# A change to a kernel

A Trainium2 kernel in Tile. Each change is traced through the code before it is run; then its result is given, and at the end why.

## The inputs

From the reference program:

~~~python
kernel_name = 'mk_macaron_d1_jaxref_r8_0da64a'
_drawn_inputs = setup_inputs
def setup_inputs(seed: int=0):
    np.random.seed(seed)
    _w = jnp.asarray
    def _L0_attn_setup():
        import jax, jax.numpy as jnp
        import numpy as np
        BATCH, SEQ, D_EMBED, N_HEADS, D_HEAD = (1, 256, 128, 16, 64)
        MASK_VAL = 10000000000.0
        key = jax.random.key(seed)
        ks = jax.random.split(key, 5)
        s = 1.0 / np.sqrt(D_EMBED).astype(np.float32)
        return {'x': jax.random.normal(ks[0], (BATCH, SEQ, D_EMBED), jnp.float32), 'W_Q': jax.random.normal(ks[1], (N_HEADS, D_HEAD, D_EMBED), jnp.float32) * s, 'W_K': jax.random.normal(ks[2], (N_HEADS, D_HEAD, D_EMBED), jnp.float32) * s, 'W_V': jax.random.normal(ks[3], (N_HEADS, D_HEAD, D_EMBED), jnp.float32) * s, 'W_O': jax.random.normal(ks[4], (N_HEADS, D_EMBED, D_HEAD), jnp.float32) * s}
    _L0_attn_in = _L0_attn_setup()
    def _L0_ffn_setup():
        import jax, jax.numpy as jnp
        import numpy as np
        NEG_INF = jnp.float32(-1000000000.0)
        def _router(x, Wr, br, top_k=2):
            logits = jnp.einsum('bsd,de->bse', x, Wr) + br
            _, top_idx = jax.lax.top_k(logits, top_k)
            num_experts = logits.shape[-1]
            mask = jnp.any(top_idx[..., None] == jnp.arange(num_experts), axis=-2)
            sparse_logits = jnp.where(mask, logits, NEG_INF)
            weights = jax.nn.softmax(sparse_logits, axis=-1)
            return (weights, top_idx, mask)
        key = jax.random.key(seed)
        ks = jax.random.split(key, 8)
        B, S, D, E, H = (4, 256, 128, 8, 512)
        sd = 1.0 / np.sqrt(D)
        sh = 1.0 / np.sqrt(H)
        x = jax.random.normal(ks[0], (B, S, D), dtype=jnp.float32)
        Wr = jax.random.normal(ks[1], (D, E), dtype=jnp.float32) * sd
        br = jnp.zeros((E,), dtype=jnp.float32)
        W1 = jax.random.normal(ks[2], (E, D, H), dtype=jnp.float32) * sd
        b1 = jnp.zeros((E, H), dtype=jnp.float32)
        W2 = jax.random.normal(ks[3], (E, H, D), dtype=jnp.float32) * sh
        b2 = jnp.zeros((E, D), dtype=jnp.float32)
        return {'x': x, 'Wr': Wr, 'br': br, 'W1': W1, 'b1': b1, 'W2': W2, 'b2': b2}
    _L0_ffn_in = _L0_ffn_setup()
    _d = {'L0_attn_x': _L0_attn_in['x'], 'L0_attn_W_Q': _L0_attn_in['W_Q'], 'L0_attn_W_K': _L0_attn_in['W_K'], 'L0_attn_W_V': _L0_attn_in['W_V'], 'L0_attn_W_O': _L0_attn_in['W_O'], 'L0_ffn_Wr': _L0_ffn_in['Wr'], 'L0_ffn_br': _L0_ffn_in['br'], 'L0_ffn_W1': _L0_ffn_in['W1'], 'L0_ffn_b1': _L0_ffn_in['b1'], 'L0_ffn_W2': _L0_ffn_in['W2'], 'L0_ffn_b2': _L0_ffn_in['b2']}
    _x0 = _d['L0_attn_x']
    _d['L0_attn_x'] = jax.random.normal(jax.random.fold_in(jax.random.key(seed), 1), (8, 512, 128), dtype=_x0.dtype)
    del _x0
    return _d
def setup_inputs(seed=0):
    import zlib
    import numpy as np
    out = dict(_drawn_inputs(seed))
    spreads = {'L0_ffn_br': (0.0, 0.1), 'L0_ffn_b1': (0.0, 0.1), 'L0_ffn_b2': (0.0, 0.1)}
    factors = {}
    for name, (base, spread) in spreads.items():
        noise = np.random.default_rng([zlib.crc32(name.encode()), seed]).standard_normal(out[name].shape)
        drawn = base * np.exp(spread * noise) if base else spread * noise
        out[name] = jnp.asarray(drawn.astype(out[name].dtype))
    for name, factor in factors.items():
        out[name] = (out[name] * factor).astype(out[name].dtype)
    return out
~~~

## The kernel

This version passes the check below. Parts that the changes do not touch are left out, as marked.

~~~python
from contextlib import ExitStack, contextmanager, nullcontext
import concourse.bass as bass
import concourse.tile as tile
from concourse import bass_isa, mybir
from concourse._compat import with_exitstack
F32 = mybir.dt.float32
F16 = mybir.dt.float16
BF = mybir.dt.bfloat16
I32 = mybir.dt.int32
AF = mybir.ActivationFunctionType
ALU = mybir.AluOpType
AX = mybir.AxisListType
PSUM = bass.MemoryType.PSUM
DRAM = bass.MemoryType.DRAM
NB, SEQ, D = 8, 512, 128
NH, DH = 16, 64
NE, HID = 8, 512
TS = SEQ // 128
WCOLS = 4 * HID
# ... lines 20 to 23 left out
FIRST, LAST = 0, NB - 1
# ... lines 25 to 28 left out
def drain(steps):
    for _ in steps:
        pass
class Kernel:
    def __init__(self, ctx, tc, a):
        self.ctx, self.tc, self.nc, self.a = ctx, tc, tc.nc, a
        self.groups = 0
        self.wdma = []
        self.pool_gate = None
        self.queued = {}
    def pool(self, name, bufs, **kw):
        return self.ctx.enter_context(self.tc.tile_pool(name=name, bufs=bufs, **kw))
    def constants(self):
# ... lines 42 to 47 stand in the diff
        nc.gpsimd.memset(maskf, 0.0)
        nc.gpsimd.affine_select(
            out=maskf, in_=maskf, pattern=[[-1, 128]], compare_op=ALU.is_ge,
            fill=-(2.0 ** 100), base=0, channel_multiplier=1,
        )
        self.mask = c.tile([128, 512], BF, name="mask")
# ... lines 54 to 61 left out
        self.lowb = c.tile([128, 128], BF, name="lowb")
        nc.vector.tensor_copy(self.lowb, low)
        self.onesb = c.tile([128, 128], BF, name="onesb")
        nc.vector.memset(self.onesb, 1.0)
        self.center = c.tile([128, 128], F32, name="center")
# ... lines 67 to 71 left out
        self.onesp = c.tile([1, 128], F32, name="onesp")
# ... lines 73 to 86 left out
        self.jf = c.tile([24, 64], F32, name="jf")
        nc.vector.tensor_copy(self.jf, ji)
        pi = c.tile([24, 1], I32, name="pi")
        nc.gpsimd.iota(pi, pattern=[[0, 1]], base=0, channel_multiplier=1)
        self.later = c.tile([24, 2], F32, name="later")
        for k in range(2):
            nc.vector.tensor_scalar(
                self.later[:, k : k + 1], pi, float(NE * (k + 1)), -1.0, ALU.is_ge, ALU.mult
            )
# ... lines 96 to 101 stand in the diff
        nc.vector.tensor_scalar(
            self.pick, self.jf[:, 0:NE], self.pf, 1.0 / D, ALU.is_equal, ALU.mult
        )
    def warm_up(self):
        ps = self.mtile([128, 2 * D], "ps_0")
        for _ in range(20):
            self.nc.tensor.matmul(ps, lhsT=self.zero[:, 0:D], rhs=self.zero, start=True, stop=True)
    def pools(self):
        self.small = self.pool("small", 4)
        self.mid = self.pool("mid", 2)
        self.xp = self.pool("x", 5)
        self.rowp = self.pool("rows", 7)
        self.pm = self.pool("pm", 2, space=PSUM)
        self.psS = self.pool("psS", 2, space=PSUM)
        self.psH = self.pool("psH", 1, space=PSUM)
        self.psZ = self.pool("psZ", 2, space=PSUM)
        self.pyf = self.pool("pyf", 1, space=PSUM)
        self.routep = self.pool("routep", 1)
        self.top = self.pool("top", 1)
        self.bx = self.pool("bx", 2)
# ... lines 122 to 128 stand in the diff
        self.A = self.c.tile([128, 2, NH, D], F16, name="A")
        self.wv = self.c.tile([128, 2, NH * DH], F16, name="wvs")
        self.wo = self.c.tile([128, 2, 8, D], F16, name="wos")
        self.room = {
            k: self.dram.tile([max(8 * len(p) + NE - 1 for p in v) * 128, 2 * D], F16, name="xs" + k)
            for k, v in ROOM.items()
        }
    def mtile(self, shape, name):
        return self.pm.tile(shape, F32, name=name, tag="m")
    def rtile(self, shape, name):
        if self.wide:
            return self.mtile(shape, name)
        return self.psH.tile(shape, F32, name=name, tag="h")
    def all_max(self, cols, name):
        ar = self.c.tile([128, cols.shape[1]], F32, name=name + "ar")
        self.nc.gpsimd.partition_all_reduce(ar, cols, 128, bass_isa.ReduceOp.max)
        return ar
    def powers(self, m, p, r):
        nc = self.nc
        nc.vector.tensor_scalar(m, m, 2.0 ** -100, None, ALU.max)
        nc.vector.tensor_scalar(
            p.bitcast(I32), m.bitcast(I32), 0x7F800000, None, ALU.bitwise_and
        )
        nc.vector.reciprocal(r, p)
    def split(self, hi, lo, w, scale):
        nc = self.nc
        nc.scalar.activation(hi, w, AF.Copy, scale=scale)
        nc.vector.scalar_tensor_tensor(lo, w, scale, hi, ALU.mult, ALU.subtract)
    def load_x(self, b, again=False):
        t = self.xp.tile([128, TS, D], F32, name="x")
        src = self.x2d[b] if again else self.a["x"][b].rearrange("(t p) d -> p t d", p=128)
        self.nc.sync.dma_start(out=t, in_=src)
        self.x[b] = t
    def load_weights(self, st):
        nc, a = self.nc, self.a
        w = {}
        w["wr"] = st.tile([128, NE], F32, name="wr")
        w["br"] = st.tile([1, NE], F32, name="br")
        w["b1"] = st.tile([3 * NE, HID], F32, name="b1")
        w["b2"] = st.tile([3 * NE, D], F32, name="b2")
        nc.sync.dma_start(out=w["wr"], in_=a["Wr"])
        nc.sync.dma_start(out=w["br"], in_=a["br"])
        nc.sync.dma_start(out=w["b1"], in_=a["b1"].unsqueeze(0).to_broadcast([3, NE, HID]))
# ... lines 172 to 186 stand in the diff
        w["wq"] = st.tile([DH, NH, D], F32, name="wq")
        w["wk"] = st.tile([DH, NH, D], F32, name="wk")
        nc.sync.dma_start(out=w["wq"], in_=a["WQ"].rearrange("a h e -> h a e"))
        nc.sync.dma_start(out=w["wk"], in_=a["WK"].rearrange("a h e -> h a e"))
    def load_last_weights(self, st, w):
        nc, a = self.nc, self.a
        w["wv"] = st.tile([128, NH * DH], F32, name="wv", tag="w10")
        w["wo"] = st.tile([128, 8, D], F32, name="wo", tag="w11")
        nc.sync.dma_start(out=w["wv"], in_=a["WV"])
        nc.sync.dma_start(out=w["wo"], in_=a["WO"].rearrange("(g p) e -> p g e", p=128))
    def maximum(self, out, src):
        self.nc.vector.tensor_reduce(out, src, AX.X, ALU.max, apply_absolute_value=True)
    def third(self, k, parts, w):
        nc = self.nc
        nc.scalar.copy(parts, w)
        if k < 2:
            nc.vector.scalar_tensor_tensor(
                w, parts, self.later[:, k : k + 1], w, ALU.mult, ALU.add
# ... lines 205 to 314 stand in the diff
                h = 4 * g + j
                nc.tensor.matmul(
# ... lines 317 to 327 stand in the diff
        r = c.tile([128, 3], F32, name="r_a")
        self.powers(ar[:, 0:3], p, r)
        self.rho = c.tile([128, 1], F32, name="rho")
# ... lines 331 to 338 left out
        nc.vector.tensor_scalar(self.u_a, p[:, 2:3], 2.0 ** -8, rr, ALU.mult, ALU.mult)
        nc.vector.tensor_scalar(self.u_a, self.u_a, rr, None, ALU.mult)
        self.u_o = c.tile([128, 1], F32, name="u_o")
# ... lines 342 to 352 stand in the diff
        with self.tc.high_priority(offset=1500) if self.urgent else nullcontext():
            st = self.small.tile([128, n, 6], F32, name=f"bst{n}", bufs=3 if n == TS else 1)
            mv = self.small.tile([128, n, 2], F32, name=f"bmv{n}", bufs=3 if n == TS else 1)
            for i, b in enumerate(seqs):
                for t in range(TS):
                    nc.vector.bn_stats(st[:, TS * i + t, :], self.x[b][:, t, :])
            for t in range(n):
                nc.vector.bn_aggr(mv[:, t, :], st[:, t, :])
            v, r, t2 = (
                self.small.tile([128, n], F32, name=f"{k}{n}", bufs=3 if n == TS else 1)
                for k in ("lnv", "lnr", "lnt")
            )
            g = nc.vector if self.early else g
            g.tensor_scalar(v, mv[:, :, 1], EPS, None, ALU.add)
            g.tensor_scalar(
                r.bitcast(I32), v.bitcast(I32), -0.5, float(0x5F3759DF), ALU.mult, ALU.add
            )
            for _ in range(3):
                g.tensor_tensor(t2, r, r, ALU.mult)
                g.tensor_tensor(t2, t2, v, ALU.mult)
                g.tensor_scalar(t2, t2, -0.5, 1.5, ALU.mult, ALU.add)
                g.tensor_tensor(r, r, t2, ALU.mult)
            if shift:
                g.tensor_tensor(t2, v, r, ALU.mult)
                g.tensor_tensor(mv[:, :, 0], mv[:, :, 0], t2, ALU.subtract)
                g.tensor_scalar(r, r, 4.0, None, ALU.mult)
            else:
                g.tensor_tensor(r, r, self.rho.to_broadcast([128, n]), ALU.mult)
        return {
            b: (mv[:, TS * i : TS * i + TS, 0:1], r[:, TS * i : TS * i + TS])
            for i, b in enumerate(seqs)
        }
    def norm(self, b, st):
        nc, x, g = self.nc, self.x[b], self.nc.gpsimd
        mean, r = st[b]
        with self.tc.high_priority(offset=1500) if self.urgent else nullcontext():
            xn = self.mid.tile([128, TS, D], F32, name="xn")
# ... lines 390 to 400 left out
    def enter(self, piece, i, b, st=None):
        nc = self.nc
        xn = self.norm(b, st or self.stats([b], shift=True))
        rows = self.rowp.tile([128, TS, 2, D], F16, name="rows")
        piece["rows"].append(rows)
        nc.scalar.copy(rows[:, :, 0, :], xn)
        e = nc.vector if self.early else nc.gpsimd
        e.tensor_tensor(rows[:, :, 1, :], xn, rows[:, :, 0, :], ALU.subtract)
        xt = self.mid.tile([128, TS, 2, D], F16, name="xrt", bufs=3)
        self.last_enter = nc.sync.dma_start_transpose(
            xt.rearrange("p t l d -> p (t l) d"), rows.rearrange("p t l d -> p (t l d)")
        ).ins
        piece["xrt", i] = xt
    def logits(self, piece, i, b):
        nc, xt = self.nc, piece["xrt", i]
        ps = self.rtile([128, TS, NE], "ps_r")
        for t in range(TS):
            for k, (wl, xl) in enumerate(((0, 0), (1, 0), (0, 1))):
                nc.tensor.matmul(
                    ps[:, t, :], lhsT=xt[:, t, xl, :], rhs=self.wr[:, wl, :],
                    start=(k == 0), stop=(k == 2),
                )
        nc.vector.tensor_scalar(
            piece["logits"][:, TS * i : TS * i + TS, :], ps, self.u_r, None, ALU.mult
        )
    def open_piece(self, seqs, name):
        T = TS * len(seqs)
        nblk = 2 * T + NE - 1
        lp = self.routep
        piece = {
            "seqs": seqs, "T": T, "nblk": nblk, "rows": [], "name": name,
            "logits": lp.tile([128, T, NE], F32, name="lg" + name),
# ... lines 433 to 435 left out
            "sel": lp.tile([3 * NE, nblk], BF, name="sel" + name),
# ... lines 437 to 441 left out
    def clear(self, k, first, last):
        r = self.room[k][first * 128 : last * 128, :].rearrange("(p r) c -> p r c", p=128)
        self.nc.sync.dma_start(
            out=r, in_=self.zero.unsqueeze(1).to_broadcast([128, last - first, 2 * D])
        )
    def behind(self, ins):
        return nullcontext() if ins is None else self.tc.issue_after(ins)
    def top_two(self, L, T):
        nc, tp = self.nc, self.top
        shape = [128, T, NE]
        r8 = self.r8.unsqueeze(1).to_broadcast(shape)
        m = [tp.tile([128, T], F32, name=f"tm{k}") for k in range(2)]
        oh = [tp.tile(shape, F32, name=f"oh{k}") for k in range(2)]
        v = tp.tile(shape, F32, name="tv")
        iv = tp.tile([128, T], F32, name="ti")
        src = L
        for k in range(2):
            nc.vector.tensor_reduce(m[k], src, AX.X, ALU.max)
            nc.vector.tensor_tensor(v, src, m[k].unsqueeze(2).to_broadcast(shape), ALU.is_equal)
            nc.vector.tensor_tensor(v, v, r8, ALU.mult)
            nc.vector.tensor_reduce(iv, v, AX.X, ALU.max)
            nc.vector.tensor_tensor(oh[k], r8, iv.unsqueeze(2).to_broadcast(shape), ALU.is_equal)
            if k == 0:
# ... lines 465 to 471 stand in the diff
        ex = tp.tile([128, 3, T], F32, name="ex")
        nc.vector.tensor_tensor(ex[:, 0, :], m[0], mm, ALU.subtract)
        nc.vector.tensor_tensor(ex[:, 1, :], m[1], mm, ALU.subtract)
        nc.vector.tensor_scalar(ex[:, 2, :], mm, -1.0, NEG, ALU.mult, ALU.add)
        nc.scalar.activation(ex, ex, AF.Exp)
        den = tp.tile([128, T], F32, name="tden")
# ... lines 478 to 498 stand in the diff
            pool, tag = ((self.psS, "s"), (self.psZ, "z"))[n // 2 % 2]
            hps = pool.tile([128, 512], F32, name="hps", tag=tag)
            for k, (wl, xl) in enumerate(PAIRS):
                nc.tensor.matmul(
                    hps, lhsT=w[:, wl * 512 + q * 128 : wl * 512 + q * 128 + 128],
                    rhs=xt[:, :, xl, :], start=(k == 0), stop=(k == 2),
                )
            h = self.bh.tile([128, 2, 512], F16, name="h")
            nc.scalar.activation(h[:, 0, :], hps, AF.Relu)
            nc.vector.scalar_tensor_tensor(
                h[:, 1, :], hps, 0.0, h[:, 0, :], ALU.max, ALU.subtract
            )
            return h
        count = 4 * NE
        h = {n: first(n) for n in range(2)}
        for n in range(count):
            if n + 2 < count:
                h[n + 2] = first(n + 2)
            e, q = divmod(n, 4)
            w = weights(e)
            if q == 0:
# ... lines 520 to 526 stand in the diff
            for t in range(TS):
                for k, (wl, hl) in enumerate(PAIRS):
                    c = 1024 + wl * 512 + q * 128
                    nc.tensor.matmul(
                        y[:, t, :], lhsT=h[n][:, hl, t * 128 : t * 128 + 128],
                        rhs=w[:, c : c + 128], start=False, stop=(q == 3 and k == 2 and t == TS - 1),
# ... lines 533 to 552 stand in the diff
                    i, before.name,
                    mybir.DependencyInfo(
                        mybir.DependencyClass.NoSync, mybir.DependencyReason.DATA
                    ),
                    reason="in_order",
                )
            self.queued[i.engine] = i
    def dispatch(self, piece):
        nc, tc = self.nc, self.tc
        T, nblk, L = piece["T"], piece["nblk"], piece["logits"]
        tp = self.top
        shape = [128, T, NE]
        m, oh, r8 = self.top_two(L, T)
        M = tp.tile([128, T + 1, NE], BF, name="tM")
        nc.vector.tensor_tensor(M[:, 0:T, :], oh[0], oh[1], ALU.add)
        nc.vector.memset(M[:, T, :], 0.0)
        yield
        ps = self.rtile([128, T + 1, NE], "ps_k")
        nc.tensor.matmul(ps, lhsT=self.lowb, rhs=M, start=True, stop=False)
# ... lines 572 to 581 left out
        wide = nb.unsqueeze(1).to_broadcast([128, NE, NE])
# ... lines 583 to 585 left out
        v = tp.tile(shape, F32, name="tv")
        R = tp.tile(shape, F32, name="tl2")
        nc.vector.tensor_tensor(R, ps[:, 0:T, :], base.unsqueeze(1).to_broadcast(shape), ALU.add)
        pf = tp.tile([128, T, 2], F32, name="pf")
        for k in range(2):
            nc.vector.tensor_tensor(v, oh[k], R, ALU.mult)
            nc.vector.tensor_reduce(pf[:, :, k], v, AX.X, ALU.add)
        nc.vector.tensor_copy(piece["pos"], pf)
        ti = tp.tile([128, NE, NE], F32, name="ttri2")
        nc.vector.tensor_tensor(ti, self.tri, wide, ALU.mult)
        incl = tp.tile([128, NE], F32, name="incl")
        nc.vector.tensor_reduce(incl, ti, AX.X, ALU.add)
        K = 3 * NE
        ge = tp.tile([K, nblk, NE], BF, name="ge")
        nc.vector.tensor_tensor(
            ge, self.jf[:, 0:nblk].unsqueeze(2).to_broadcast([K, nblk, NE]),
            incl[0:K, :].unsqueeze(1).to_broadcast([K, nblk, NE]), ALU.is_ge,
        )
        ef = tp.tile([K, nblk], F32, name="ef")
# ... lines 605 to 612 stand in the diff
        yield from self.dispatch(piece)
        yield
        group = f"scatter{self.groups}"
        self.groups += 1
        for t in range(T):
            for k in range(2):
                ins = nc.gpsimd.indirect_dma_start(
# ... lines 620 to 624 left out
                ins = ins.ins
                tc.declare_no_dep(ins, group=group, reason="the rows written are distinct")
                tc.add_to_no_dep_group(group, ins)
            yield
    def fetch(self, piece, j):
# ... lines 630 to 646 left out
        wt = self.bw.tile([128, WCOLS], F16, name="wt")
        ins = nc.sync.dma_start(
# ... lines 649 to 656 left out
        wt, xt, c = piece["wt", j], piece["xt", j // 4], j % 4 * 128
        hps = (self.psS if self.wide else self.psH).tile(
            [128, 4, 128], F32, name="hps", tag="s" if self.wide else "h"
        )
# ... lines 661 to 674 left out
    def blocks(self, piece):
        nc = self.nc
        nblk = piece["nblk"]
        drain(piece["send"])
# ... lines 679 to 711 left out
    def combine(self, piece, i, b, t):
        nc, x = self.nc, self.x[b]
        drain(piece["work"])
# ... lines 715 to 749 left out
        self.tp = self.pool("tp", 3)
    def attn_in(self, b):
        nc = self.nc
        xn = self.norm(b, self.stats([b], shift=False))
        rows = self.mid.tile([128, 2, TS, D], F16, name="arow")
        nc.scalar.copy(rows[:, 0], xn)
        e = nc.vector if self.early else nc.gpsimd
        last = e.tensor_tensor(rows[:, 1], xn, rows[:, 0], ALU.subtract)
        xt = self.ap.tile([128, 2, SEQ], F16, name="axt")
        nc.sync.dma_start_transpose(
            xt.rearrange("p l (t d) -> p (l t) d", d=128), rows.rearrange("p l t d -> p (l t d)")
        )
        return {"b": b, "xt": xt, "last": last.ins}
# ... lines 763 to 770 left out
        ps = self.mtile([128, 512], "ps_v")
# ... lines 772 to 777 left out
        ps = ps.rearrange("p (h d) -> p h d", d=DH)
# ... lines 779 to 782 left out
        ps = self.mtile([128, 512], "ps_y")
# ... lines 784 to 799 left out
        ps = self.psS.tile([128, 512], F32, name="ps_s", tag="s")
# ... lines 801 to 870 left out
    def attn_out(self, s, i):
        nc, b = self.nc, s["b"]
        ps = self.mtile([128, D], "ps_o")
        n = 0
        for half in range(2):
            for c in range(4):
                for wl, zl in PAIRS:
                    nc.tensor.matmul(
                        ps, lhsT=s["zT", half][:, i, zl * 4 + c, :],
# ... lines 880 to 884 left out
        nc.vector.scalar_tensor_tensor(
            x[:, i, :], ps, self.u_o, x[:, i, :], ALU.mult, ALU.add
# ... lines 887 to 889 left out
    def run(self):
        nc = self.nc
        self.early = True
        self.wide = True
# ... lines 894 to 896 left out
        p1 = [self.open_piece(s, f"a{i}") for i, s in enumerate(FFN1)]
        p2 = [self.open_piece(s, f"b{i}") for i, s in enumerate(FFN2)]
        where1 = {b: (p, i) for p in p1 for i, b in enumerate(p["seqs"])}
        where2 = {b: (p, i) for p in p2 for i, b in enumerate(p["seqs"])}
        where2[LAST] = None
# ... lines 902 to 942 stand in the diff
        for h in range(2):
            self.project(seqs[0], h)
        self.early = False
        self.wide = False
        N = NB * 8
        events, paced = [], []
        def at(t, f, *args):
            events.append((t, f, args))
        def pace(gen, units, t0, t1):
            paced.append([gen, units, t0, t1, 0])
        def tick(t):
            events.sort(key=lambda e: e[0])
            while events and events[0][0] <= t:
                _, f, args = events.pop(0)
# ... lines 957 to 971 left out
        def enter(p, i, b):
            with self.behind(self.pool_gate):
                self.enter(p, i, b)
# ... lines 975 to 1037 left out
        for i, b in enumerate(p2[2]["seqs"]):
            drain(self.finish(p2[2], i, b))
        for t in range(TS):
            self.attn_out(seqs[LAST], t)
        self.early = True
        ends["rows"].clear()
        self.enter(ends, 0, LAST)
        self.logits(ends, 0, LAST)
        wts = {}
        def fetched(e):
            if e not in wts:
                wts[e] = self.bw.tile([128, WCOLS], F16, name="wt")
                with self.behind(self.wdma[-1]):
                    nc.sync.dma_start(out=wts[e], in_=self.wd[e])
            return wts[e]
# ... lines 1053 to 1059 stand in the diff
        nc.sync.dma_start(
            out=self.a["out"][LAST].rearrange("(t p) d -> p t d", p=128), in_=self.x[LAST]
        )
@with_exitstack
def macaron(ctx: ExitStack, tc: tile.TileContext, a):
    Kernel(ctx, tc, a).run()
def kernel(**inputs):
    import numpy as np
    import concourse.bacc as bacc
    from concourse.bass_utils import run_bass_kernel_spmd
    i = {k: np.asarray(v) for k, v in inputs.items()}
    host = {
# ... lines 1072 to 1074 left out
        "WV": i["L0_attn_W_V"].reshape(NH * DH, D).T,
# ... lines 1076 to 1095 left out
~~~

## The check

Each version is built for the chip and then run in the instruction-level simulator with its race detector on. The run must end, and the outputs must be finite and agree with the reference within bounds. A version can fail by a data race, a semaphore race, a deadlock, NaN or inf, wrong values, a read of memory that it has not written, or a refusal by the build. The simulator fills memory that was never written with NaN and refuses most reads of bytes that still belong to an earlier tile. Tile gives a tile its slot at its first write; tiles of one tag take their slots in the order in which the code first writes them, while other ready work may be reordered; a deadlock over slots is found when the kernel is built.

## Change 1, to the kernel above

~~~diff
--- before.py
+++ after.py
@@ -42,6 +42,9 @@
         nc = self.nc
         c = self.pool("const", 1)
         self.c = c
+        self.lift = c.tile([128, 2], F32, name="lift")
+        nc.vector.memset(self.lift[:, 0:1], 2.0 ** 3)
+        nc.vector.memset(self.lift[:, 1:2], 2.0 ** 12)
         self.zero = c.tile([128, 2 * D], F16, name="zero")
         nc.vector.memset(self.zero, 0.0)
         maskf = c.tile([128, 128], F32, name="maskf")
@@ -96,6 +99,14 @@
         nc.vector.tensor_scalar(pi, pi, NE - 1, None, ALU.bitwise_and)
         self.pf = c.tile([24, 1], F32, name="pf")
         nc.vector.tensor_copy(self.pf, pi)
+        nc.vector.tensor_scalar(pi, pi, NE - 2, None, ALU.bitwise_and)
+        pe = c.tile([24, 1], F32, name="pe")
+        nc.vector.tensor_copy(pe, pi)
+        self.pair = c.tile([24, NE // 2], F32, name="pair")
+        nc.vector.tensor_scalar(
+            self.pair, self.jf[:, 0:NE].rearrange("p (g k) -> p g k", k=2)[:, :, 0], pe, None,
+            ALU.is_equal,
+        )
         self.one_hot = c.tile([3 * NE, NE], BF, name="one_hot")
         nc.vector.tensor_scalar(self.one_hot, self.jf[:, 0:NE], self.pf, None, ALU.is_equal)
         self.pick = c.tile([3 * NE, NE], BF, name="pick")
@@ -122,7 +133,7 @@
         self.bw = self.pool("bw", 5)
         self.bh = self.pool("bh", 4)
         self.by = self.pool("by", 2)
-        self.gp = self.pool("gp", 4)
+        self.gp = self.pool("gp", 3)
         self.dram = self.pool("dram", 1, space=DRAM)
         self.x = {}
         self.x2d = self.dram.tile([NB, 128, TS, D], F32, name="x2d")
@@ -172,15 +183,13 @@
         nc.sync.dma_start(out=w["b2"], in_=a["b2"].unsqueeze(0).to_broadcast([3, NE, D]))
         w["w1"] = [st.tile([128, 2, HID], F32, name=f"w1{g}", tag=f"w1{g}") for g in range(4)]
         w["w2"] = [st.tile([128, 2, 4, D], F32, name=f"w2{g}") for g in range(4)]
-        for g in range(4):
-            e = slice(2 * g, 2 * g + 2)
-            nc.sync.dma_start(out=w["w1"][g], in_=a["W1"][e].rearrange("e d h -> d e h"))
-        self.load_w2(w, 0)
+        self.load_pair(w, 0)
         return w
-    def load_w2(self, w, g):
-        self.nc.sync.dma_start(
-            out=w["w2"][g],
-            in_=self.a["W2"][2 * g : 2 * g + 2].rearrange("e (q p) d -> p e q d", p=128),
+    def load_pair(self, w, g):
+        nc, a, e = self.nc, self.a, slice(2 * g, 2 * g + 2)
+        nc.sync.dma_start(out=w["w1"][g], in_=a["W1"][e].rearrange("e d h -> d e h"))
+        nc.sync.dma_start(
+            out=w["w2"][g], in_=a["W2"][e].rearrange("e (q p) d -> p e q d", p=128)
         )
     def load_more_weights(self, st, w):
         nc, a = self.nc, self.a
@@ -205,110 +214,101 @@
             )
     def bound(self, out, junk, w):
         return self.nc.scalar.activation(junk, w, AF.Abs, accum_out=out).ins
-    def scale(self, cols, name, lift, p, s):
-        nc = self.nc
-        ar = self.all_max(cols, name)
-        m = self.c.tile([128, 1], F32, name=name + "m")
-        nc.vector.tensor_reduce(m, ar, AX.X, ALU.max)
-        self.powers(m, p, s)
-        nc.vector.tensor_scalar(s, s, lift, None, ALU.mult)
-    def weights(self, st, w, ends):
+    def first_steps(self, st, w, ends):
         nc, c = self.nc, self.c
         self.wd = self.dram.tile([NE, 128, WCOLS], F16, name="wd")
-        wst = [st.tile([128, 2, WCOLS], F16, name=f"wst{g}") for g in range(4)]
-        mx = st.tile([128, 9], F32, name="mx")
-        mxr = st.tile([128, 1], F32, name="mxr")
-        s = c.tile([128, 3], F32, name="s_f")
-        p = c.tile([128, 3], F32, name="p_f")
-        b1 = st.tile([3 * NE, HID], BF, name="b1s")
+        w["st"] = [st.tile([128, 2, WCOLS], F16, name=f"wst{g}") for g in range(4)]
+        w["b1s"] = st.tile([3 * NE, HID], BF, name="b1s")
+        w["b1m"] = st.tile([128, 1], F32, name="b1m")
+        w["hot"] = [c.tile([3 * NE, 2], BF, name=f"hot{g}") for g in range(4)]
         self.b2 = c.tile([3 * NE, D], BF, name="b2s")
-        b2 = st.tile([3 * NE, D], BF, name="b2p")
-        self.wr = c.tile([128, 2, NE], F16, name="wrs")
-        self.u_r = c.tile([128, 1], F32, name="u_r")
-        nc.vector.memset(mx[:, 4:5], 0.0)
-        self.maximum(mx[0:NE, 4:5], w["b1"][0:NE])
-        self.third(0, b1, w["b1"])
+        self.u_y = c.tile([128, 4], F32, name="u_y")
+        s_y = c.tile([128, 4], F32, name="s_y")
+        w["sy"] = s_y
+        nc.vector.memset(w["b1m"], 0.0)
+        self.maximum(w["b1m"][0:NE, :], w["b1"][0:NE])
+        self.third(0, w["b1s"], w["b1"])
         self.enter(ends, 0, FIRST)
         for g in range(1, 4):
-            self.load_w2(w, g)
-        nc.vector.tensor_scalar(mx[0:NE, 4:5], mx[0:NE, 4:5], 1.0 / D, None, ALU.mult)
-        ps_r = self.mtile([128, NE], "ps_wr")
-        nc.tensor.matmul(ps_r, lhsT=self.center, rhs=w["wr"], start=True, stop=False)
-        nc.tensor.matmul(ps_r, lhsT=self.onesp, rhs=w["br"], start=False, stop=True)
-        self.third(1, b1, w["b1"])
-        self.third(2, b1, w["b1"])
-        def w1_bound(g):
-            self.maximum(mx[:, g : g + 1], w["w1"][g].rearrange("p e h -> p (e h)"))
-        def w2_bound(g):
-            self.bound(
-                mx[:, 5 + g : 6 + g], wst[g][:, 0, 1024:2048],
-                w["w2"][g].rearrange("p e q d -> p (e q d)"),
-            )
-        where = [(self.psS, "s"), (self.psS, "s"), (self.psZ, "z"), (self.psZ, "z"),
-                 (self.psH, "h"), (self.pyf, "y"), (self.pm, "m"), (self.psZ, "z")]
+            self.load_pair(w, g)
+        self.third(1, w["b1s"], w["b1"])
+        ps = self.mtile([128, NE], "ps_wr")
+        nc.tensor.matmul(ps, lhsT=self.center, rhs=w["wr"], start=True, stop=False)
+        nc.tensor.matmul(ps, lhsT=self.onesp, rhs=w["br"], start=False, stop=True)
+        mx = st.tile([128, 2], F32, name="mxr")
+        self.maximum(mx[:, 0:1], ps)
+        nc.vector.tensor_scalar(mx[:, 1:2], w["b1m"], 1.0 / D, None, ALU.mult)
+        self.third(2, w["b1s"], w["b1"])
+        m = self.all_max(mx, "r")
+        w["b1m"] = m[:, 1:2]
+        p = c.tile([128, 1], F32, name="p_r")
+        s = c.tile([128, 1], F32, name="s_r")
+        self.powers(m[:, 0:1], p, s)
+        nc.vector.tensor_scalar(s, s, 2.0 ** 5, None, ALU.mult)
+        self.u_r = c.tile([128, 1], F32, name="u_r")
+        nc.vector.tensor_scalar(self.u_r, p, 2.0 ** -7, None, ALU.mult)
+        self.wr = c.tile([128, 2, NE], F16, name="wrs")
+        self.split(self.wr[:, 0, :], self.wr[:, 1, :], ps, s)
+    def pair_weights(self, st, w, g):
+        nc, c, wst = self.nc, self.c, w["st"][g]
+        mx = st.tile([128, 2], F32, name="mx", bufs=2)
+        self.maximum(mx[:, 0:1], w["w1"][g].rearrange("p e h -> p (e h)"))
+        self.bound(mx[:, 1:2], wst[:, 0, 1024:2048], w["w2"][g].rearrange("p e q d -> p (e q d)"))
+        yield
         w1c = []
-        def center(e):
-            pool, tag = where[e]
-            ps = pool.tile([128, HID], F32, name="ps_w1", tag=tag)
+        for k in range(2):
+            ps = self.mtile([128, HID], "ps_w1")
             nc.tensor.matmul(
-                ps, lhsT=self.center, rhs=w["w1"][e // 2][:, e % 2, :], start=True, stop=False
+                ps, lhsT=self.center, rhs=w["w1"][g][:, k, :], start=True, stop=False
             )
             nc.tensor.matmul(
-                ps, lhsT=self.pick[:, e : e + 1].to_broadcast([3 * NE, 128]), rhs=b1,
-                start=False, stop=True,
+                ps, lhsT=self.pick[:, 2 * g + k : 2 * g + k + 1].to_broadcast([3 * NE, 128]),
+                rhs=w["b1s"], start=False, stop=True,
             )
             w1c.append(ps)
-        def w1_split(e):
-            we = wst[e // 2][:, e % 2]
-            self.split(we[:, 0:512], we[:, 512:1024], w1c[e], s[:, 0:1])
-        def w2_split(e):
-            we = wst[e // 2][:, e % 2]
+        m = self.all_max(mx, f"f{g}")
+        nc.vector.tensor_tensor(m[:, 0:1], m[:, 0:1], w["b1m"], ALU.max)
+        p = c.tile([128, 2], F32, name=f"p_f{g}")
+        s = c.tile([128, 2], F32, name=f"s_f{g}")
+        self.powers(m, p, s)
+        nc.vector.tensor_tensor(s, s, self.lift, ALU.mult)
+        yield
+        for k in range(2):
+            self.split(wst[:, k, 0:512], wst[:, k, 512:1024], w1c[k], s[:, 0:1])
+            if k == 0:
+                s_y = w["sy"][:, g : g + 1]
+                nc.vector.tensor_scalar(s_y, s[:, 0:1], 4.0, s[:, 1:2], ALU.mult, ALU.mult)
+                nc.vector.tensor_scalar(
+                    w["hot"][g], self.one_hot[:, 2 * g : 2 * g + 2], s_y[0 : 3 * NE, :], None,
+                    ALU.mult,
+                )
+                nc.vector.tensor_scalar(
+                    self.u_y[:, g : g + 1], p[:, 0:1], 2.0 ** -18, p[:, 1:2], ALU.mult, ALU.mult
+                )
+            yield
+        for k in range(2):
             self.split(
-                we[:, 1024:1536], we[:, 1536:2048],
-                w["w2"][e // 2][:, e % 2].rearrange("p q d -> p (q d)"), s[:, 1:2],
-            )
-            if e % 2 == 1:
-                g = e // 2
+                wst[:, k, 1024:1536], wst[:, k, 1536:2048],
+                w["w2"][g][:, k].rearrange("p q d -> p (q d)"), s[:, 1:2],
+            )
+            if k == 1:
                 self.last_wd = nc.sync.dma_start(
-                    out=self.wd[2 * g : 2 * g + 2].rearrange("e p c -> p e c"), in_=wst[g]
+                    out=self.wd[2 * g : 2 * g + 2].rearrange("e p c -> p e c"), in_=wst
                 ).ins
-        w1_bound(0)
-        self.maximum(mxr, ps_r)
-        self.scale(mxr, "r", 2.0 ** 5, p[:, 2:3], s[:, 2:3])
-        self.split(self.wr[:, 0, :], self.wr[:, 1, :], ps_r, s[:, 2:3])
-        nc.vector.tensor_scalar(self.u_r, p[:, 2:3], 2.0 ** -7, None, ALU.mult)
-        for e in range(7):
-            center(e)
-            if e % 2 == 1:
-                w1_bound(e // 2 + 1)
-        for k in range(3):
-            self.third(k, b2, w["b2"])
-        self.scale(mx[:, 0:5], "f0", 2.0 ** 3, p[:, 0:1], s[:, 0:1])
-        w2_bound(0)
-        w2_bound(1)
-        self.logits(ends, 0, FIRST)
-        for e in range(3):
-            w1_split(e)
-        center(7)
-        w2_bound(2)
-        w1_split(3)
-        w2_bound(3)
-        self.scale(mx[:, 5:9], "f1", 2.0 ** 12, p[:, 1:2], s[:, 1:2])
-        for e in range(4, 8):
-            w1_split(e)
-        self.u_y = c.tile([128, 1], F32, name="u_y")
-        nc.vector.tensor_scalar(
-            self.u_y, p[:, 0:1], 2.0 ** -18, p[:, 1:2], ALU.mult, ALU.mult
-        )
-        s_y = c.tile([128, 1], F32, name="s_y")
-        nc.vector.tensor_scalar(s_y, s[:, 0:1], 4.0, s[:, 1:2], ALU.mult, ALU.mult)
-        nc.vector.tensor_scalar(self.b2, b2, s_y[0 : 3 * NE, :], None, ALU.mult)
-        w2_split(0)
-        return [wst[e // 2][:, e % 2] for e in range(NE)], w2_split
+            yield
+    def pairs_done(self, w):
+        nc, K = self.nc, 3 * NE
+        v = self.c.tile([K, 4], F32, name="syv")
+        nc.vector.tensor_tensor(v, self.pair, w["sy"][0:K, :], ALU.mult)
+        self.s_y = self.c.tile([K, 1], F32, name="sye")
+        nc.vector.tensor_reduce(self.s_y, v, AX.X, ALU.add)
+        self.hot = self.c.tile([K, NE], BF, name="hot")
+        nc.vector.tensor_scalar(self.hot, self.one_hot, self.s_y, None, ALU.mult)
     def attn_weights(self, st, w):
         nc, c = self.nc, self.c
         A = [st.tile([128, 8, D], F32, name="A32", tag=f"w1{2 + g}") for g in range(2)]
         mx = st.tile([128, 6], F32, name="mx2")
+        self.load_last_weights(st, w)
         for g in range(4):
             ps = self.mtile([128, 4, D], "ps_a")
             for j in range(4):
@@ -317,11 +317,15 @@
                     ps[:, j, :], lhsT=w["wk"][:, h, :], rhs=w["wq"][:, h, :], start=True, stop=True
                 )
             nc.scalar.copy(A[g // 2][:, g % 2 * 4 : g % 2 * 4 + 4, :], ps)
+            yield
         for g in range(4):
             Ag = A[g // 2][:, g % 2 * 4 : g % 2 * 4 + 4]
             self.maximum(mx[:, 2 + g : 3 + g], Ag.rearrange("p h d -> p (h d)"))
+            if g % 2 == 1:
+                yield
         self.maximum(mx[:, 0:1], w["wv"])
-        self.maximum(mx[:, 1:2], w["wo"].rearrange("p g e -> p (g e)"))
+        self.bound(mx[:, 1:2], self.wo[:, 0], w["wo"].rearrange("p g e -> p (g e)"))
+        yield
         ar = self.all_max(mx, "a")
         nc.vector.tensor_reduce(ar[:, 2:3], ar[:, 2:6], AX.X, ALU.max)
         p = c.tile([128, 3], F32, name="p_a")
@@ -342,11 +346,17 @@
         nc.vector.tensor_scalar(
             self.u_o, p[:, 0:1], 2.0 ** -19, p[:, 1:2], ALU.mult, ALU.mult
         )
-        self.split(self.wv[:, 0], self.wv[:, 1], w["wv"], s[:, 0:1])
+        yield
         for g in range(2):
             h = slice(8 * g, 8 * g + 8)
             self.split(self.A[:, 0, h], self.A[:, 1, h], A[g], s[:, 2:3])
-        self.split(self.wo[:, 0], self.wo[:, 1], w["wo"], s[:, 1:2])
+            yield
+        self.split(self.wv[:, 0], self.wv[:, 1], w["wv"], s[:, 0:1])
+        yield
+        nc.scalar.activation(self.wo[:, 0], w["wo"], AF.Copy, scale=s[:, 1:2])
+        nc.gpsimd.tensor_scalar(w["wo"], w["wo"], s[:, 1:2], None, ALU.mult)
+        nc.gpsimd.tensor_tensor(self.wo[:, 1], w["wo"], self.wo[:, 0], ALU.subtract)
+        yield
     def stats(self, seqs, shift):
         nc, g = self.nc, self.nc.gpsimd
         n = TS * len(seqs)
@@ -465,7 +475,7 @@
                 src = tp.tile(shape, F32, name="tl2")
                 nc.vector.scalar_tensor_tensor(src, oh[0], -3e38, L, ALU.mult, ALU.add)
         return m, oh, r8
-    def shares(self, m, T, out):
+    def shares(self, m, oh, T, out):
         nc, tp = self.nc, self.top
         mm = tp.tile([128, T], F32, name="mm")
         nc.vector.tensor_scalar(mm, m[0], NEG, None, ALU.max)
@@ -478,21 +488,31 @@
         nc.vector.tensor_tensor(den, ex[:, 0, :], ex[:, 1, :], ALU.add)
         nc.vector.scalar_tensor_tensor(den, ex[:, 2, :], NE - 2.0, den, ALU.mult, ALU.add)
         nc.vector.reciprocal(den, den)
-        nc.vector.tensor_scalar(den, den, self.u_y, None, ALU.mult)
         for k in range(2):
-            nc.vector.tensor_tensor(out[:, :, k], ex[:, k, :], den, ALU.mult)
-    def dense(self, b, piece, weights):
+            nc.vector.tensor_tensor(ex[:, k, :], ex[:, k, :], den, ALU.mult)
+        if out is None:
+            return ex
+        v = tp.tile([128, T, NE], F32, name="tv")
+        u = tp.tile([128, T], F32, name="ti")
+        for k in range(2):
+            nc.vector.tensor_tensor(
+                v.rearrange("p t (g k) -> p t g k", k=2),
+                oh[k].rearrange("p t (g k) -> p t g k", k=2),
+                self.u_y.unsqueeze(1).unsqueeze(3).to_broadcast([128, T, 4, 2]), ALU.mult,
+            )
+            nc.vector.tensor_reduce(u, v, AX.X, ALU.add)
+            nc.vector.tensor_tensor(out[:, :, k], ex[:, k, :], u, ALU.mult)
+    def dense(self, b, piece, weights, hot):
         nc, x = self.nc, self.x[b]
         xt = piece["xrt", 0]
         m, oh, _ = self.top_two(piece["logits"], TS)
-        w2 = self.top.tile([128, TS, 2], F32, name="w2")
-        self.shares(m, TS, w2)
+        ex = self.shares(m, oh, TS, None)
         shape = [128, TS, NE]
-        wt = self.top.tile(shape, F32, name="wts")
+        share = self.top.tile(shape, F32, name="share")
         for k in range(2):
-            wide = w2[:, :, k : k + 1].to_broadcast(shape)
+            wide = ex[:, k, :].unsqueeze(2).to_broadcast(shape)
             nc.vector.tensor_tensor(oh[k], oh[k], wide, ALU.mult)
-        nc.vector.tensor_tensor(wt, oh[0], oh[1], ALU.add)
+        nc.vector.tensor_tensor(share, oh[0], oh[1], ALU.add)
         def first(n):
             e, q = divmod(n, 4)
             w = weights(e)
@@ -520,7 +540,7 @@
                 pool, tag = ((self.pyf, "y"), (self.psH, "h"))[e % 2]
                 y = pool.tile([128, TS, D], F32, name="yps", tag=tag)
                 nc.tensor.matmul(
-                    y, lhsT=self.one_hot[:, e : e + 1].to_broadcast([3 * NE, 128]),
+                    y, lhsT=hot(e).to_broadcast([3 * NE, 128]),
                     rhs=self.b2.unsqueeze(1).to_broadcast([3 * NE, TS, D]),
                     start=True, stop=False,
                 )
@@ -533,20 +553,35 @@
                     )
             del h[n]
             if q == 3:
-                for t in range(TS):
-                    nc.vector.scalar_tensor_tensor(
-                        x[:, t, :], y[:, t, :], wt[:, t, e : e + 1], x[:, t, :],
-                        ALU.mult, ALU.add,
+                if e % 2 == 0:
+                    wt = self.top.tile([128, TS, 2], F32, name="wt", bufs=2)
+                    nc.vector.tensor_scalar(
+                        wt, share[:, :, e : e + 2], self.u_y[:, e // 2 : e // 2 + 1], None, ALU.mult
                     )
+                if e == NE - 1 or self.early:
+                    for t in range(TS):
+                        nc.vector.scalar_tensor_tensor(
+                            x[:, t, :], y[:, t, :], wt[:, t, e % 2 : e % 2 + 1], x[:, t, :],
+                            ALU.mult, ALU.add,
+                        )
+                else:
+                    yw = self.mid.tile([128, TS, D], F32, name="xn")
+                    for t in range(TS):
+                        nc.scalar.activation(
+                            yw[:, t, :], y[:, t, :], AF.Copy, scale=wt[:, t, e % 2 : e % 2 + 1]
+                        )
+                    nc.gpsimd.tensor_tensor(x, x, yw, ALU.add)
             yield
     @contextmanager
-    def in_order(self):
+    def in_order(self, *engines):
         traced = self.nc.cur_bb.bb.instructions
         last = traced[-1]
         yield
         assert traced is self.nc.cur_bb.bb.instructions
         start = next(k for k in reversed(range(len(traced))) if traced[k] is last) + 1
         for i in traced[start:]:
+            if i.engine not in engines:
+                continue
             before = self.queued.get(i.engine)
             if before is not None:
                 self.tc.add_manual_dep(
@@ -605,8 +640,10 @@
         nc.vector.tensor_reduce(ef, ge, AX.X, ALU.add)
         nc.vector.tensor_scalar(ef, ef, NE - 1.0, None, ALU.min)
         nc.vector.tensor_copy(piece["eid"], ef[0:1, :])
-        nc.vector.tensor_scalar(piece["sel"], ef, self.pf, None, ALU.is_equal)
-        self.shares(m, T, piece["w"])
+        nc.vector.tensor_scalar(
+            piece["sel"], ef, self.pf, self.s_y, ALU.is_equal, ALU.mult
+        )
+        self.shares(m, oh, T, piece["w"])
     def scatter(self, piece):
         nc, tc, T = self.nc, self.tc, piece["T"]
         assert len(piece["rows"]) == len(piece["seqs"])
@@ -902,41 +939,80 @@
         logits = self.routep.tile([128, TS, NE], F32, name="lg")
         ends = {"rows": [], "logits": logits}
         with self.tc.tile_pool(name="stage", bufs=1) as st:
-            with self.in_order():
+            PE, ACT, DVE, POOL, SP = (
+                e.engine for e in (nc.tensor, nc.scalar, nc.vector, nc.gpsimd, nc.sync)
+            )
+            with self.in_order(PE, ACT, DVE, SP):
                 self.warm_up()
                 self.load_x(FIRST)
                 w = self.load_weights(st)
-                first, w2_split = self.weights(st, w, ends)
+                self.first_steps(st, w, ends)
                 self.load_more_weights(st, w)
                 for b in (1, 2, 3, 4):
                     self.load_x(b)
-                e = 1
-                for n, _ in enumerate(self.dense(FIRST, ends, lambda e: first[e])):
-                    if n % 2 == 0 and e < NE:
-                        w2_split(e)
-                        e += 1
-            with self.behind(self.last_wd):
-                self.load_last_weights(st, w)
-            self.attn_weights(st, w)
+                pairs = [self.pair_weights(st, w, g) for g in range(4)]
+                next(pairs[0])
+                next(pairs[0])
+                for k in range(3):
+                    self.third(k, self.b2, w["b2"])
+                self.logits(ends, 0, FIRST)
+                for _ in range(3):
+                    next(pairs[0])
+            self.early = False
+            with self.in_order(PE, ACT, DVE):
+                attn = self.attn_weights(st, w)
+                def route():
+                    p = p1[0]
+                    m = self.stats(p["seqs"], shift=True)
+                    yield
+                    yield
+                    yield
+                    for i, b in enumerate(p["seqs"]):
+                        self.enter(p, i, b, m)
+                        yield
+                    yield
+                    yield
+                    for i, b in enumerate(p["seqs"]):
+                        self.logits(p, i, b)
+                    yield
+                    yield from p["send"]
+                routing = route()
+                plan = {n: [routing] for n in (*range(6, 14), 22, *range(24, 32))}
+                for g in range(1, 4):
+                    for n in range(7):
+                        plan.setdefault(8 * g - 8 + n, []).append(pairs[g])
+                for n in range(22, 32):
+                    plan.setdefault(n, []).append(attn)
+                plan[1].append(pairs[0])
+                def weights(e):
+                    return w["st"][e // 2][:, e % 2]
+                def hot(e):
+                    return w["hot"][e // 2][:, e % 2 : e % 2 + 1]
+                for n, _ in enumerate(self.dense(FIRST, ends, weights, hot)):
+                    for g in plan.get(n, []):
+                        next(g, None)
+                    if n == 21:
+                        self.pairs_done(w)
+                drain(attn)
+                drain(routing)
+            self.clear("a", 0, 31)
+            self.clear("b", 0, 47)
+            p = p1[1]
             self.urgent = False
-            self.early = False
-            for p, k in ((p1[0], "a"), (p1[1], "b")):
-                m = self.stats(p["seqs"][0:2], shift=True)
-                for i, b in enumerate(p["seqs"]):
-                    if i == 2:
-                        for later in p["seqs"][2:]:
-                            self.load_x(later)
-                        m.update(self.stats(p["seqs"][2:], shift=True))
-                    self.enter(p, i, b, m)
-                    self.logits(p, i, b)
-                with self.behind(self.last_enter):
-                    self.clear(k, 0, {"a": 31, "b": 47}[k])
-                drain(p["send"])
+            m = self.stats(p["seqs"][0:2], shift=True)
+            for i, b in enumerate(p["seqs"]):
+                if i == 2:
+                    for later in p["seqs"][2:]:
+                        self.load_x(later)
+                    m.update(self.stats(p["seqs"][2:], shift=True))
+                self.enter(p, i, b, m)
+                self.logits(p, i, b)
+            drain(p["send"])
             self.urgent = True
         self.attn_pools()
-        seqs = {}
         self.early = True
-        seqs[0] = self.attn_in(0)
+        with self.in_order(PE, ACT, DVE):
+            seqs = {0: self.attn_in(0)}
         self.pool_gate = None
         for t in range(TS):
             self.values(seqs[0], 0, t)
@@ -1053,7 +1129,7 @@
         for e in range(4):
             fetched(e)
         n = 0
-        for _ in self.dense(LAST, ends, fetched):
+        for _ in self.dense(LAST, ends, fetched, lambda e: self.hot[:, e : e + 1]):
             n += 1
             if n % 4 == 0:
                 fetched(min(n // 4 + 3, NE - 1))
~~~

### Trace

1. Hunks in order.
 - `constants`: adds `lift` [128,2], `pe` and `pair` [24,4].
 - Pools: `gp` goes from 4 to 3 buffers.
 - Weight loads: `load_pair` loads W1 and W2 per pair.
 - `weights` and `scale` become `first_steps`, `pair_weights` (a generator) and `pairs_done`. The W1 centring products move from tags s, z, h, y and m to tag `m` only.
 - `attn_weights` becomes a generator with `wo` split partly on GpSimd.
 - `shares` and `dense` take per-pair `u_y` and `hot`. The FIRST pass accumulates through `yw` (tag `xn`).
 - `in_order` takes engines.
 - `dispatch` scales `sel` by `s_y`.
 - `run`: routing of `p1[0]` is interleaved with dense, and both `clear` calls move after `drain(routing)`.

2. New constants. `pair` compares `jf` at columns 0,2,4,6 with `pe` = partition & 6, so row p is hot at column (p&7)//2. `jf` is written by `tensor_copy(self.jf, ji)` and `pi` by the earlier masked ops, both before these reads. `pairs_done` multiplies by `sy[0:K]` [24,4] and reduces to [24,1]. That yields the scale of each expert's own pair. Shapes agree.

3. Generator counts. `pair_weights` yields six times: bounds; centre and powers; split k=0; split k=1; w2 k=0; w2 k=1. `pairs[0]` gets two calls, then three, then one at n=1. Trip n=2 calls `first(4)`, expert 1's W1, split at call 4. Expert 1's W2 is first read at n=4, after call 6. Pair 1 runs on n=0..6 with call 6 at n=5, and `first(8)` comes at n=6. Pair 3 runs on n=16..22, with call 6 at n=21, and `pairs_done` follows it. No weight is read before its write.

4. Tag `m` during the first pair. `self.pm = self.pool("pm", 2, space=PSUM)` gives two slots. First writes in order are `ps_0` (warm_up), `ps_wr`, then on `pairs[0]` call 2 `ps = self.mtile([128, HID], "ps_w1")` for k=0 and k=1. `ps_0` has no later reader, and `ps_wr` is last read by `self.split(self.wr[:, 0, :], ...)` in `first_steps`, which is traced earlier. Both slots therefore go to `w1c[0]` and `w1c[1]`. They are read only by `self.split(wst[:, k, 0:512], ..., w1c[k], ...)` on calls 3 and 4.

5. Between calls 2 and 3 stands `self.logits(ends, 0, FIRST)`. It does `ps = self.rtile([128, TS, NE], "ps_r")`, and `rtile` returns `self.mtile` if `self.wide`. `run` sets `self.wide = True` at its top and `self.wide = False` only after the projections. Lines 894 to 896 are not printed, but the printed diff context shows no other setting. So `ps_r` is a third live tile of tag `m`. Does some order still let it through?

6. Without edges on the engines, the splits of call 3 could run early and free a slot. But the whole block is in `with self.in_order(PE, ACT, DVE, SP):`, which on exit chains every traced instruction of one engine behind the one before it. On Vector, the trace order is: powers of pair 0, the b2 `third` ops, the logits `tensor_scalar(piece["logits"]..., ps, self.u_r, ...)`, then `scalar_tensor_tensor(lo, w, scale, hi, ...)` of `split` k=0.
 - The logits `tensor_scalar` reads `ps_r`, so it needs the logits matmuls.
 - The first logits matmul needs a slot of tag `m`, so it needs the release of `w1c[0]`.
 - That release needs every reader of `w1c[0]`, including the Vector half of `split` k=0.
 - That Vector instruction is chained behind the logits `tensor_scalar`.
 The cycle is closed. Releasing `w1c[1]` does not help, since its Vector reader is later still. Nor can `ps_r` take a slot before the `w1c` tiles: the PE chain and the order of first writes within a tag put it third.

7. Is this a count that disagreed with the passing code? There the centring tiles came from the `where` list. Only e=6 took `(self.pm, "m")` before `logits`, leaving one `m` slot for `ps_r`, and `center(7)` used tag z. The old code kept that slot free; the new one does not. The difference is real.

8. Later holds of `m`. Pair 1's tiles are held from n=1 to n=3, pair 2's from n=9 to n=11 and pair 3's from n=17 to n=19. Routing is called at n=6..13; its eighth call, n=13, makes the logits, with no pair tile held. Dispatch's `ps_k` comes from n=24, and `ps_a` comes from n=22, one at a time. These do not collide; only the first pair does.

9. Order of `clear`. The old loop traced `self.clear(k, ...)` before `drain(p["send"])`. Now `route` ends in `yield from p["send"]`, `drain(routing)` completes it, and then `self.clear("a", 0, 31)` zeroes room "a". The old loop paired `p1[0]` with "a". The setting of `send` is left out, but `blocks` drains it and `scatter` holds the indirect writes. On that reading the zeros land after the scattered rows. The no-dep group covers only the scatters, so the clear is ordered behind them and wipes the rows of `p1[0]`. That would give wrong values if a run were reached.

10. Operands of the rest. GpSimd touches `w["wo"]`, `self.wo`, `x` and `yw`, all SBUF, and the Trainium skill's PSUM page bars it only from PSUM. `yw` reads PSUM through ScalarE, which is legal. The A tiles reuse tags `w12` and `w13` after pair 3's last W1 read (centring at n=17), and attn begins at n=22. `wv` and `wo` reuse `w10` and `w11`, whose readers are older. In `top`, `share` and `wt` are names separate from dispatch's, and dense's `oh` tiles are dead before its first yield. Nothing here fails earlier.

11. Weighing. Two faults stand. The slot cycle on tag `m` around the first `logits` holds on every schedule and is met when the kernel is built. The late clear of room "a" would show only after a run. The forecast is a deadlock over PSUM slots found at build time.

Verdict before the run: it deadlocks (chance of passing: 4 in 100).

### Result

The version deadlocked.

~~~text
DeadlockException: Deadlock detected!
Tile ps_r_386 (needed by I-387, InstMatmult from kernel.py::429) is waiting for a slot of tag 'm' of pool 'pm' (bufs=2); all of that tag's slots are held by ps_w1_366, ps_w1_369.
Tile wo_1149 (needed by I-1151, InstDMACopy from kernel.py::205) is waiting for a slot of tag 'w11' of pool 'stage' (bufs=1); all of that tag's slots are held by w11_256.
Tile x_1581 (needed by I-1582, InstDMACopy from kernel.py::171) is waiting for a slot of tag 'x' (without tag= or offset=, a tile's tag is its name) of pool 'x' (bufs=5); all of that tag's slots are held by x_245, x_355, x_357, x_359, x_361.
If the tiles on a line above must be live at the same time, raise bufs= for their tag or give some of them another tag.
  line 1167, in kernel: with tile.TileContext(nc, schedule_with_timeline_sim=True) as tc:
~~~

## Trying a fix

Step 6 found this cycle: `ps_r_386` waits at I-387 for tag 'm' of 'pm' (bufs=2), held by `ps_w1_366` and `ps_w1_369`. Tracing the logits before the centring closes it without more PSUM. Step 9's late clear of room "a" must also precede the scatter.

~~~diff
--- before.py
+++ after.py
@@ -953,8 +953,8 @@
                 pairs = [self.pair_weights(st, w, g) for g in range(4)]
                 next(pairs[0])
+                self.logits(ends, 0, FIRST)
                 next(pairs[0])
                 for k in range(3):
                     self.third(k, self.b2, w["b2"])
-                self.logits(ends, 0, FIRST)
                 for _ in range(3):
                     next(pairs[0])
@@ -976,4 +976,5 @@
                         self.logits(p, i, b)
                     yield
+                    self.clear("a", 0, 31)
                     yield from p["send"]
                 routing = route()
@@ -996,5 +997,4 @@
                 drain(attn)
                 drain(routing)
-            self.clear("a", 0, 31)
             self.clear("b", 0, 47)
             p = p1[1]
~~~

`ps_r` now takes an `m` slot after `ps_wr` and is read on Vector before either `ps_w1` tile is written, so every slot release precedes its next use in the chains. The waits for `wo_1149` and `x_1581` should be consequences. The zeros of room "a" now precede its scatter. Remaining risk: left-out lines of `dispatch` and `scatter`, and an SBUF total or slot order that the deadlock hid. Chance of passing: 82 in 100.

The patched version passed the check.

The pass confirms that the cycle is cured, and the waits for `wo_1149` and `x_1581` went with it. The forecast's "before either `ps_w1` tile is written" is false: the first can take the slot that `ps_wr` frees. Only the second needs `ps_r` read. The patch gives up centring pair 0 ahead of the logits. Moving the clear rests on the left-out `send` and was not tested alone; the patched version was not run on a chip.

## Why change 1 failed

A tile that waits for a slot can only be served if the readers of some holder do not wait, directly or through other instructions, for the first write of that tile. `in_order` makes trace order such a wait on each engine that it is given. Here the Vector reader of each `ps_w1` tile waits behind the Vector reader of `ps_r`, which needs that first write. The earlier kernel spread centring over `where`, with one `m` tile of it before `logits`, so `ps_r` had the other slot.

On a chip. The build stops while the instructions are being ordered, so no program exists and nothing reaches a chip.

The trace in hindsight. The forecast was right; steps 4 to 6 decided it, and the message settles the doubt about `self.wide` in step 5.

Step 8's counts hold if `p1[0]` has two sequences. FFN1 is left out, but only sequences 0 to 4 are loaded before `p1[1]` takes the statistics of its first two, which leaves two for `p1[0]`. The logits then come in call 3 + 2 + 2 + 1 = 8, at n=13. If the left-out `send` is the generator of `scatter`, call 9 at n=22 ends at the first yield of `dispatch`, and call 10 at n=24 writes `ps_k`.

Step 1 is too broad on one point: in the FIRST pass only experts 0 to 6 go through `yw`. The last expert takes the branch `e == NE - 1 or self.early` and is added to `x` directly on Vector. This has no bearing on the deadlock.

Step 9's late `clear("a", 0, 31)` was never run. The patched version traces it in `route`, in call 9 at n=22, before `yield from p["send"]`. Step 9 rests partly on left-out lines, and the pass does not show that the late clear would have given wrong values.

To carry over. When tiles move onto one PSUM tag inside a block that chains engines in trace order, count the tiles live at each new first write. Where all slots are held, check that the readers of some holder do not wait, through the chains or through data, for that first write.
